# A change to a kernel

A Trainium2 kernel in raw Bass. Each change is traced through the code before it is run; then its result is given, and at the end why.

## The inputs

The reference program's inputs, by name, type and shape:

~~~text
x: float32 [8, 128, 512]
ctx_4096: float32 [8, 128, 512]
pos_BxS2: int32 [8, 128]
mask_BxSxS2_bk0: bool [8, 128, 128]
mask_Bx1x4096_ff1: float32 [8, 1, 512]
mask_BxSxS2_ik0: int32 [8, 128, 128]
L0_xattn_position_bias: float32 [32, 128, 128]
L0_xattn_ln_weight: float32 [512]
L0_xattn_w_q: float32 [4096, 512]
L0_xattn_w_k: float32 [4096, 512]
L0_xattn_w_v: float32 [4096, 512]
L0_xattn_w_out: float32 [512, 4096]
L0_ffn_W_base: float32 [512, 512]
L0_ffn_b_base: float32 [512]
L0_ffn_W_router: float32 [8, 512]
L0_ffn_b_router: float32 [8]
L0_ffn_lora_A: float32 [8, 512, 16]
L0_ffn_lora_B: float32 [8, 16, 512]
L1_xattn_Wq: float32 [64, 128]
L1_xattn_bq: float32 [64]
L1_xattn_Wk: float32 [64, 128]
L1_xattn_bk: float32 [64]
L1_xattn_Wv: float32 [64, 128]
L1_xattn_bv: float32 [64]
L1_xattn_Wo: float32 [128, 64]
L1_xattn_bo: float32 [128]
L1_ffn_weight: int8 [512, 512]
L1_ffn_weight_scales: float16 [512]
L1_ffn_bias: float16 [1, 512]
L2_xattn_Wq: float32 [512, 4096]
L2_xattn_Wk: float32 [512, 1024]
L2_xattn_Wv: float32 [512, 1024]
L2_xattn_Wo: float32 [4096, 512]
L2_ffn_w1: float32 [1376, 512]
L2_ffn_w2: float32 [1376, 512]
L2_ffn_w3: float32 [512, 1376]
L3_xattn_Wq: float32 [512, 4096]
L3_xattn_Wk: float32 [512, 1024]
L3_xattn_Wv: float32 [512, 1024]
L3_xattn_Wo: float32 [4096, 512]
L3_xattn_q_norm_w: float32 [128]
L3_xattn_k_norm_w: float32 [128]
L3_ffn_A_w: float32 [512, 512]
L3_ffn_B_w: float32 [512, 512]
L3_ffn_Wq_w: float32 [16, 512]
L3_ffn_keys: float32 [64, 16]
~~~

## The kernel

This version passes the check below. Parts that the changes do not touch are left out, as marked.

~~~python
import math
from contextlib import ExitStack
import numpy as np
import concourse.bass as bass
from concourse import mybir
F32 = mybir.dt.float32
F32R = mybir.dt.float32r
BF16 = mybir.dt.bfloat16
F16 = mybir.dt.float16
I32 = mybir.dt.int32
I8 = mybir.dt.int8
U8 = mybir.dt.uint8
# ... lines 13 to 15 left out
P = 128
NB = 8
D = 512
DC = D // P
NT = NB * P
BANK = 512
# ... lines 22 to 27 left out
NF4_BLOCK = 64
# ... lines 29 to 32 left out
class Steps:
    def __init__(self, engine, sem, base=0):
        self.engine, self.sem, self.base, self.n = engine, sem, base, 0
# ... lines 36 to 40 left out
class Stage:
    def __init__(self, nc, name):
        self.nc, self.name, self.ctx, self.sems = nc, name, ExitStack(), []
# ... lines 44 to 47 left out
    def sb(self, name, shape, dt=F32):
        return self.ctx.enter_context(self.nc.sbuf_tensor(f"{self.name}_{name}", shape, dt))
    def ps(self, name, shape, dt=F32):
# ... lines 51 to 55 left out
def mm3(nc, out, lhs, rhs, first=True, last=True):
    for i, (a, b) in enumerate(PASSES):
        ins = nc.tensor.matmul(out, lhs(a), rhs(b), start=first and i == 0, stop=last and i == 2)
    return ins
def load_stage(nc, x, ident, ctx_t, x_in, ident_in, ctxt_in):
    st = Stage(nc, "load")
# ... lines 62 to 64 left out
    with nc.Block() as block:
        @block.sync
        def _(sp):
            sp.dma_start(raw[:, :, :], ctxt_in.rearrange("(c p) t -> p c t", p=P)).then_inc(ctx_loaded, 16)
            sp.dma_start(x[:, :, :], x_in.rearrange("b t d -> t b d")).then_inc(loaded, 16)
            sp.dma_start(ident[:, :], ident_in).then_inc(loaded, 16)
            sp.wait_ge(loaded, 32)
        @block.scalar
        def _(act):
            act.wait_ge(ctx_loaded, 16)
            for c in range(DC):
                nc.scalar.activation(ctx_t[:, HI, c, :], raw[:, c, :], ACT.Copy).then_inc(hi_done, 1)
        @block.vector
        def _(dve):
            for c in range(DC):
                dve.wait_ge(hi_done, c + 1)
                nc.vector.tensor_tensor(ctx_t[:, LO, c, :], raw[:, c, :],
                                        ctx_t[:, HI, c, :].bitcast(F32), ALU.subtract).then_inc(lo_done, 1)
            dve.wait_ge(lo_done, DC)
    st.close()
class Norm:
    def __init__(self, st):
        self.stats = st.sb("stats", [P, NB, 6])
        self.mv = st.sb("mv", [P, NB, 2])
        self.var = st.sb("var", [P, NB])
        self.rstd = st.sb("rstd", [P, NB])
        self.half = st.sb("half", [P, 16])
        self.var_ready, self.rstd_ready = st.sem("var_ready"), st.sem("rstd_ready")
        self.half_set = st.sem("half_set")
# ... lines 94 to 110 left out
def norm_stage(nc, name, x, ident, h_t, lnw_in=None):
    st = Stage(nc, name)
# ... lines 113 to 201 left out
class Place:
    def __init__(self, g, per, n):
        self.before = g * per + n if n or not isinstance(g, int) else g * per
        self.through = g * per + (n + 1)
        self.slot = n % 2
        self.turn = g * (per // 2) + (n // 2 + 1)
        self.filled = n >= 2 or not isinstance(g, int) or g > 0
        self.last_but_one = g * per + (n - 1) if self.filled else None
class Plan:
    def __init__(self, name, hpg, own_kv=False, kvb=1, rope=False, qknorm=False, out_every=2, scale=1.0):
        self.name, self.hpg, self.own_kv, self.kvb = name, hpg, own_kv, kvb
        self.rope, self.qknorm, self.out_every, self.scale = rope, qknorm, out_every, scale
        self.groups = H // hpg
        self.kvh = hpg if own_kv else 1
        self.keys = kvb * P
        self.vcols = self.kvh * P
        self.v_per = BANK // self.vcols
        self.v_tiles = NB * kvb // self.v_per
        self.s_tiles = NB * self.keys // BANK
        self.b_per_s = NB // self.s_tiles
    def q_keys(self, head):
        return [("q", head, 0), ("q", head, 1)]
    def k_keys(self):
        if self.qknorm:
            return [("kt", t) for t in range(4)]
        return [("k", h, half) for h in range(self.kvh) for half in range(2)]
    def v_keys(self):
        return [] if self.qknorm else [("v", t) for t in range(self.v_tiles)]
# ... lines 230 to 239 left out
    def segment_a(self, j, last=False):
        q_next, _, kv_next = self.in_segment(j, last)
# ... lines 242 to 249 left out
    def a_order(self, last=False):
# ... lines 251 to 261 left out
    def segment_w(self, j, last=False):
        q = [("q", j + 3)] if not (last and j + 3 >= self.hpg) else []
        out = [("o", j)] + q if (j + 1) % self.out_every == 0 else q + [("o", j)]
# ... lines 265 to 267 left out
    def w_order(self, last=False):
        return [w for j in range(self.hpg) for w in self.segment_w(j, last)]
    def all_w(self):
        order = self.first_w()
        for g in range(self.groups):
            for kind, n, *slot in self.w_order(g == self.groups - 1):
# ... lines 274 to 310 stand in the diff
    def set_up_on_vector(self, dve):
        dve.sem_inc(self.t_used, 2)
        dve.sem_inc(self.done, 1)
    def load(self, act, column, blocks):
        cols = blocks * NF4_BLOCK
        act.dma_start(self.w[:, 0:cols], self.flat_in[:, bass.ds(column, cols)]).then_inc(self.loaded, 16)
# ... lines 317 to 345 stand in the diff
                act.wait_ge(self.v_ready, number + 1)
            act.wait_ge(self.t_used, m + 1)
            self.nc.scalar.activation(self.t[:, (15 * n + i - 1) % 2, 0:cols], self.w[:, 0:cols], ACT.Identity,
                                      bias=self.shifts[:, i - 1:i], scale=self.SCALE).then_inc(self.t_ready, 1)
# ... lines 350 to 358 stand in the diff
            if i == 0:
                steps = Steps(dve, self.own, number * 4)
                dve.wait_ge(self.loaded, number * 16 + 16)
                dve.wait_ge(self.done, number + 1)
                steps.mark(nc.vector.tensor_reduce(top, w_blocks, AX.X, ALU.max, apply_absolute_value=True))
                steps.wait()
                steps.mark(nc.vector.tensor_scalar(inv, top, 0.0, None, ALU.is_equal))
                steps.wait()
                steps.mark(nc.vector.tensor_tensor(inv, inv, top, ALU.add))
                steps.wait()
                steps.mark(nc.vector.reciprocal(inv, inv))
                steps.wait()
# ... lines 371 to 377 stand in the diff
                                        ALU.mult).then_inc(self.done, 1)
                continue
# ... lines 380 to 383 left out
            t = self.t[:, (15 * n + i - 1) % 2, 0:cols]
            if i == 1:
                dve.wait_ge(self.stored, number * 16 + 16)
                ins = nc.vector.tensor_scalar(acc, t, c, 0.0, inner, outer)
            else:
                dve.wait_ge(self.t_used, m + 2)
# ... lines 390 to 402 stand in the diff
                    nf4=None):
    st = Stage(nc, plan.name)
    hpg, keys, kvh, kvb = plan.hpg, plan.keys, plan.kvh, plan.kvb
    rope, qknorm = plan.rope, plan.qknorm
    masked, biased = mask_in is not None, bias_in is not None
    bps, NS, NG = plan.b_per_s, plan.s_tiles, plan.groups
# ... lines 409 to 417 left out
    kt = st.sb("kt", [P, kvh, 2, NB * keys], F32R)
    v = st.sb("v", [P, 2, NB * kvb, plan.vcols], F32R)
    prob = st.sb("prob", [P, 2, NB, keys])
    pt = st.sb("pt", [P, 2, 2, BANK], F32R)
    ot = st.sb("ot", [P, plan.out_every, 2, NT], F32R)
    top = st.sb("top", [P, 2, NB])
    shift = st.sb("shift", [P, 2, NB])
# ... lines 425 to 442 stand in the diff
    if rope:
        cos, sin = rope_sb
# ... lines 445 to 473 left out
    rounding = Rounding(nc, st, *nf4, NG) if nf4 else None
    def side_steps(engine, emit_name, g, last):
# ... lines 476 to 482 stand in the diff
    n_first_ms, n_group_ms = len(plan.ms_of(plan.first_a())), len(plan.ms_of(plan.a_order()))
    n_first_rot, n_group_rot = len(plan.rot_of(plan.first_a())), len(plan.rot_of(plan.a_order()))
    n_set = 1 + (3 if qknorm else 0)
    class Orders:
        def __init__(self, g=None, last=False):
            first = g is None
            self.a_keys = plan.first_a() if first else plan.a_order(last)
            w_keys = plan.first_w() if first else plan.w_order(last)
            at = 0 if first else g
            def places(keys, first_n, group_n):
                return {k: Place(at, group_n, i + (0 if first else first_n)) for i, k in enumerate(keys)}
            fa, ga = plan.first_a(), plan.a_order()
            self.a = places(self.a_keys, len(fa), len(ga))
            self.hi = places(plan.hi_of(self.a_keys), len(plan.hi_of(fa)), len(plan.hi_of(ga)))
            self.ms = places(plan.ms_of(self.a_keys), len(plan.ms_of(fa)), len(plan.ms_of(ga)))
            self.rot = places(plan.rot_of(self.a_keys), len(plan.rot_of(fa)), len(plan.rot_of(ga)))
            self.w = places(w_keys, n_first_w, n_group_w)
# ... lines 500 to 503 left out
    with nc.Block() as block:
        @block.sync
        def _(sp):
# ... lines 507 to 509 left out
            if masked:
                sp.dma_start(words, mask_in.rearrange("b q k -> q b k")).then_inc(mask_loaded, 16)
# ... lines 512 to 524 left out
            def group(g, last):
                w = Orders(g, last).w
                for j in range(hpg):
                    for key in plan.segment_w(j, last):
                        load_piece(w[key])
                    if biased and plan.in_segment(j, last)[0]:
                        sp.wait_ge(bias_ready, g * hpg + (j + 1))
# ... lines 532 to 534 left out
        def _(pool):
# ... lines 536 to 583 left out
            if not masked:
                nc.gpsimd.memset(inv[:, :, :], 0.0).then_inc(pool_set, 1)
            else:
                pool.wait_ge(mask_loaded, 16)
                nc.gpsimd.tensor_scalar(neg[:, :, :], mask, 0.0, NEG, ALU.is_equal, ALU.mult).then_inc(pool_set, 1)
# ... lines 589 to 607 left out
            def group(g, last):
                o = Orders(g, last)
                steps = Steps(pool, pool_own, g * n_group_w + n_first_w)
                for j in range(hpg):
                    q_next, score_next, kv_next = plan.in_segment(j, last)
# ... lines 613 to 617 left out
                    before = 1 if rope and (j + 1) % plan.out_every == 0 else 0 if rope else 2
                    pieces = plan.segment_w(j, last)
                    for n, key in enumerate(pieces + [None]):
# ... lines 621 to 627 left out
                        if key[0] == "o" and plan.out_every == 2 and j % 2 == 0:
                            if j > 0:
                                pool.wait_ge(a_ready, o.a["o", j - 1, NB - 1].through)
                            elif not (isinstance(g, int) and g == 0):
                                pool.wait_ge(a_ready, g * n_group_a + (n_first_a - len(plan.v_keys())))
# ... lines 633 to 647 left out
        def _(pe):
# ... lines 649 to 685 left out
            def values(o):
                for key in plan.v_keys():
                    out = tile_of_a(o.a[key])
                    for i in range(plan.v_per):
                        n = key[1] * plan.v_per + i
                        b, src = n // kvb, (ctx_t, h_t)[n % kvb]
                        for c in range(DC):
                            ins = mm3(nc, out[:, i * plan.vcols:(i + 1) * plan.vcols],
                                      lambda p: src[:, p, c, b * P:(b + 1) * P],
                                      lambda p: wv[:, p, c, :, :], c == 0, c == DC - 1)
                    ins.then_inc(a_ready, 1)
# ... lines 697 to 714 left out
            def weighed(j, head, n):
                col = (j if plan.own_kv else 0) * P
                pe.wait_ge(o_used, head * 2 + (n + 1))
                for t in range(n * NS // 2, (n + 1) * NS // 2):
                    pe.wait_ge(t_used, head * NS + (t + 3))
                    for i in range(bps):
                        b = t * bps + i
                        for s in range(kvb):
                            cols = slice((i * kvb + s) * P, (i * kvb + s + 1) * P)
# ... lines 724 to 763 left out
            def group(g, last):
                o = Orders(g, last)
                for j in range(hpg):
                    head = g * hpg + j
                    q_next, score_next, kv_next = plan.in_segment(j, last)
# ... lines 769 to 834 left out
                    if kv_next and not qknorm:
                        pe.wait_ge(split_done, o.w["v", 1, kvh - 1].through)
                        values(o)
            body(pe, group)
        @block.scalar
        def _(act):
# ... lines 841 to 843 left out
            def query_hi(o, head, half):
                cols, key = slice(half * BANK, (half + 1) * BANK), ("q", head, half)
                if rope:
                    rotated_hi(o, key, qt[:, head % 2, HI, cols])
                    return
                if qknorm:
                    act.wait_ge(a_ready, o.a[key].through)
                    nc.scalar.activation(q2[:, cols], pa[:, o.a[key].slot, :], ACT.Square).then_inc(sq_done, 1)
                hi(o, key, qt[:, head % 2, HI, cols])
            def rotated_hi(o, key, dst):
                tile = key[2] + (2 if key[0] == "k" else 0)
                act.wait_ge(rot_sum, o.rot[key].through)
                nc.scalar.activation(dst, rot[:, tile, 0, :], ACT.Copy).then_inc(rot_hi, 1)
# ... lines 857 to 863 stand in the diff
                n = key[1]
                if key[0] == "kt":
# ... lines 866 to 870 left out
                nc.scalar.activation(kn[:, n // 2 % 2, n % 2 * 2:n % 2 * 2 + 2, :], src[:, :, 0, :], ACT.Copy)
                nc.scalar.activation(v[:, HI, 2 * n:2 * n + 2, :], src[:, :, 1, :], ACT.Copy).then_inc(a_hi, 1)
# ... lines 873 to 879 stand in the diff
                if masked:
                    act.wait_ge(shift_ready, head + 1)
                for t in tiles:
                    if not masked:
                        act.wait_ge(shift_ready, head * NS + (t + 1))
                    for i in range(bps):
                        b = t * bps + i
                        src, scale = prob[:, slot, b, :], plan.scale
                        if not masked:
                            src, scale = pscore[:, t % 2, i * keys:(i + 1) * keys], qsc[:, slot, b:b + 1]
                        ins = nc.scalar.activation(prob[:, slot, b, :], src, ACT.Exp, bias=shift[:, slot, b:b + 1],
# ... lines 891 to 896 left out
            def weighed_hi(j, head, n):
                act.wait_ge(o_ready, head * 2 + (n + 1))
                nc.scalar.activation(ot[:, j % plan.out_every, HI, n * BANK:(n + 1) * BANK], pout[:, n, :],
# ... lines 900 to 915 left out
            def group(g, last):
                o = Orders(g, last)
                side = side_steps(act, "scalar", g, last)
                for j in range(hpg):
                    head = g * hpg + j
                    q_next, score_next, kv_next = plan.in_segment(j, last)
# ... lines 922 to 924 left out
                    if NS == 4:
# ... lines 926 to 937 left out
                        if kv_next:
                            for key in plan.joint_keys():
                                joint_hi(o, key)
                                if key == ("kt", 2):
                                    exps((j + 1) % 2, head + 1, (0, 1))
                            exps((j + 1) % 2, head + 1, (2, 3))
                        continue
                    if not kv_next:
                        side("exps", j)
                    if score_next and not kv_next:
                        exps((j + 1) % 2, head + 1, (0, 1))
                    side("queries", j)
                    if q_next and (kv_next or not rope):
                        query_hi(o, j + 2, 0)
                    side("weighed", j)
                    weighed_hi(j, head, 0)
                    weighed_hi(j, head, 1)
                    if q_next and rope and not kv_next:
                        query_hi(o, j + 2, 0)
                    if kv_next:
                        keys_hi(o, side)
                    side("queries_1", j)
                    if q_next:
                        query_hi(o, j + 2, 1)
# ... lines 962 to 971 stand in the diff
        def _(dve):
            def lo(o, key, dst, hi_part, scale=None):
# ... lines 974 to 980 left out
            def rotate(o, key):
                half = key[2]
                tile, cols = half + (2 if key[0] == "k" else 0), slice(half * BANK, (half + 1) * BANK)
                src = pa[:, o.a[key].slot, :]
                dve.wait_ge(a_ready, o.a[key].through)
                parts = o.rot[key[0], key[1], 0].before
                if not isinstance(parts, int) or parts:
                    dve.wait_ge(rot_lo, parts)
                nc.vector.tensor_tensor(rot[:, tile, 0, :], src, cos[:, cols], ALU.mult)
                nc.vector.tensor_tensor(rot[0:64, tile, 1, :], src[64:128, :], sin[0:64, cols], ALU.mult)
                ins = nc.vector.tensor_tensor(rot[64:128, tile, 1, :], src[0:64, :], sin[64:128, cols], ALU.mult)
# ... lines 992 to 998 left out
            def query_lo(o, head, half):
                if rope:
                    rotate(o, ("q", head, half))
                else:
                    cols = slice(half * BANK, (half + 1) * BANK)
                    lo(o, ("q", head, half), qt[:, head % 2, LO, cols], qt[:, head % 2, HI, cols])
            def rotated_query_lo(o, head, half):
                cols = slice(half * BANK, (half + 1) * BANK)
                rotated_lo(o, ("q", head, half), qt[:, head % 2, LO, cols], qt[:, head % 2, HI, cols])
            def keys_lo(o, side=None):
                if rope:
                    for key in plan.k_keys():
# ... lines 1011 to 1017 stand in the diff
                n = key[1]
                if key[0] == "kt":
                    cols = slice(n * BANK, (n + 1) * BANK)
                    lo(o, key, kt[:, 0, LO, cols], kt[:, 0, HI, cols], kw[:, :])
# ... lines 1022 to 1032 left out
                dve.wait_ge(rs_ready, o.ms["kn", t].through)
                nc.vector.tensor_tensor(kn[:, t % 2, :, :], kn[:, t % 2, :, :],
                                        krs[:, t, :, None].broadcast_to([P, 4, P]), ALU.mult).then_inc(kn_ready, 1)
# ... lines 1036 to 1042 stand in the diff
            def shifts(slot, head, tiles, steps):
                if not masked:
                    for t in tiles:
                        bs = slice(t * bps, (t + 1) * bps)
                        dve.wait_ge(s_ready, head * NS + (t + 1))
                        steps.mark(nc.vector.reduce_max(top[:, slot, bs], pscore[:, t % 2, :].rearrange("p (b k) -> p b k", k=keys), AX.X))
                        steps.wait()
                        nc.vector.scalar_tensor_tensor(shift[:, slot, bs], top[:, slot, bs], -1.0, qsc[:, slot, bs],
                                                       ALU.mult, ALU.mult).then_inc(shift_ready, 1)
                    return
                if biased:
                    dve.wait_ge(bias_ready, head + 1)
                for t in range(NS):
                    bs = slice(t * bps, (t + 1) * bps)
                    dve.wait_ge(s_ready, head * NS + (t + 1))
                    add = bias[:, bs, :] if biased else neg[:, bs, :]
                    nc.vector.tensor_tensor(prob[:, slot, bs, :], pscore[:, t % 2, :].rearrange("p (b k) -> p b k", k=keys),
                                            add, ALU.add).then_inc(s_used, 1)
                dve.wait_ge(s_used, head * NS + NS)
                steps.mark(nc.vector.reduce_max(top[:, slot, :], prob[:, slot, :, :], AX.X))
# ... lines 1063 to 1065 left out
                nc.vector.tensor_scalar(shift[:, slot, :], top[:, slot, :], -plan.scale, None, ALU.mult).then_inc(shift_ready, 1)
            def inverse(slot, head, steps, halves=(0, 1)):
                if NS == 4:
                    for half in halves:
                        bs = slice(half * 4, half * 4 + 4)
                        dve.wait_ge(exp_done, head * NS + 2 * (half + 1))
                        nc.vector.reciprocal(inv[:, slot, bs], total[:, slot, bs]).then_inc(inv_ready, 1)
                    return
                dve.wait_ge(exp_done, head + 1)
                if not biased:
                    nc.vector.reciprocal(inv[:, slot, :], total[:, slot, :]).then_inc(inv_ready, 1)
# ... lines 1077 to 1079 left out
                nc.vector.tensor_tensor(inv[:, slot, :], inv[:, slot, :], valid[:, slot, :], ALU.mult).then_inc(inv_ready, 1)
# ... lines 1081 to 1084 left out
            def weighed_lo(j, head, n):
                dve.wait_ge(o_hi, head * 2 + (n + 1))
                cols = slice(n * BANK, (n + 1) * BANK)
# ... lines 1088 to 1131 left out
            def group(g, last):
                o = Orders(g, last)
                side = side_steps(dve, "vector", g, last)
                steps = Steps(dve, own, g * own_group + own_first)
                for j in range(hpg):
                    head = g * hpg + j
                    q_next, score_next, kv_next = plan.in_segment(j, last)
# ... lines 1139 to 1184 left out
                    else:
# ... lines 1186 to 1193 left out
                        if kv_next:
                            next_shifts((0, 1))
                            side("exps", j)
                        elif q_next and rope:
                            rotated_query_lo(o, j + 2, 0)
                    if out_now:
                        dve.wait_ge(a_used, o.a["o", j, 0].before)
                        if NS == 4 and kv_next:
# ... lines 1202 to 1209 left out
                        if score_next and (NS == 4 or kv_next):
                            inverse((j + 1) % 2, head + 1, steps, (1,) if NS == 4 else (0, 1))
                        for b in range(4, NB):
                            add_output(o, j, (b,))
                            side("outputs", j, 4)
                    elif q_next and rope:
# ... lines 1216 to 1221 stand in the diff
    st.close()
MAX_POS = 512
ROOT_SCALE = float(P) ** -0.25
def rope_stage(nc, cos, sin, pos_in, iota_in, tables_in):
    st = Stage(nc, "rope")
    pos_i = st.sb("pos_i", [P, NT], I32)
# ... lines 1228 to 1235 left out
        st.sem(n) for n in ("loaded", "own", "split_done", "hot_ready", "made", "copied"))
# ... lines 1237 to 1281 left out
def ffn0_stage(nc, x, ident, h_t, base_in, side_in, lora_b_in, b_base_in, b_router_in):
    st = Stage(nc, "f0")
    SIDE = E0 * R0 + E0
# ... lines 1285 to 1287 left out
    side = st.sb("side", [P, 2, DC, SIDE], F32R)
# ... lines 1289 to 1423 left out
PH = 8
# ... lines 1425 to 1428 left out
    st = Stage(nc, name)
# ... lines 1430 to 1444 left out
def patch_attention_stage(nc, x, h, ident, ctx_in, mask_in, wqk_in, wv_in, wo_in, bqk_in, flag_in, bv_in, bo_in):
    st = Stage(nc, "a1")
# ... lines 1447 to 1455 left out
    mask = st.sb("mask", [P, 2, D])
# ... lines 1457 to 1466 left out
    top = st.sb("top", [P, 2, PH])
# ... lines 1468 to 1505 left out
    with nc.Block() as block:
        @block.sync
        def _(sp):
# ... lines 1509 to 1516 left out
            def load_mask(b, slot, sem):
                sp.dma_start(mask[:, slot, :], mask_in[bass.ds(b, 1), :].broadcast_to([P, D])).then_inc(sem, 16)
            def load(b, slot):
                load_mask(b, slot, loaded[slot])
                sp.dma_start(ctx[:, slot, :], ctx_in[bass.ds(b, 1), :, :].rearrange("o p n -> p (o n)")
                             ).then_inc(loaded[slot], 16)
# ... lines 1523 to 1658 left out
        def _(act):
# ... lines 1660 to 1664 left out
            def queries_hi(b, slot):
                for t in range(2):
                    act.wait_ge(pj_ready, b * PJ + (t + 3))
                    nc.scalar.activation(qp[:, slot, HI, t, :], pj[:, t, :], ACT.Identity, bias=bqk[:, t:t + 1]).then_inc(q_hi, 1)
# ... lines 1669 to 1738 left out
        def _(dve):
# ... lines 1740 to 1754 left out
            def keys(b, slot, steps):
# ... lines 1756 to 1770 left out
            def values(b):
                dve.wait_ge(pj_ready, b * PJ + 5)
                wait(dve, vp_ready, b)
                vt = pj[:, 0, 0:NP * DK].rearrange("p (s n) -> p s n", n=DK)
                nc.vector.tensor_tensor(v32[:, :, :], vt, bv[:, None, :].broadcast_to([P, NP, DK]), ALU.add).then_inc(v_ready, 1)
                dve.wait_ge(v_ready, b + 1)
                dve.sem_inc(pj_used, 1)
# ... lines 1778 to 1805 left out
            first = steps.n
# ... lines 1807 to 1844 left out
def ffn1_stage(nc, x, h, ident_bf, weight_in, scales_in, bias_in):
    st = Stage(nc, "f1")
    words = st.sb("words", [P, DC, D // 4], I32)
    w = st.sb("w", [P, DC, D], BF16)
    ws = st.sb("ws", [P, D], F16)
    bias = st.sb("bias", [P, D], F16)
    top = st.sb("top", [P, NB])
    scale = st.sb("scale", [P, NB])
    inv = st.sb("inv", [P, NB])
    step = st.sb("step", [P, 2, D])
# ... lines 1855 to 1862 left out
    with nc.Block() as block:
        @block.sync
        def _(sp):
            sp.dma_start(words[:, :, :], weight_in.rearrange("(c p) n -> p c n", p=P)).then_inc(loaded, 16)
            sp.dma_start(ws[:, :], scales_in.rearrange("(o n) -> o n", o=1).broadcast_to([P, D])).then_inc(loaded, 16)
            sp.dma_start(bias[:, :], bias_in.broadcast_to([P, D])).then_inc(loaded, 16)
        @block.scalar
        def _(act):
            act.wait_ge(loaded, 48)
            nc.scalar.activation(w[:, :, :], words[:, :, :].bitcast(I8), ACT.Copy).then_inc(w_ready, 1)
# ... lines 1873 to 1899 left out
        def _(dve):
# ... lines 1901 to 1908 left out
            for b in range(NB):
# ... lines 1910 to 1913 left out
                nc.vector.tensor_scalar(q[:, b, :], step[:, b % 2, :], -128.0, None, ALU.max).then_inc(q_ready, 1)
# ... lines 1915 to 1926 left out
def ffn2_stage(nc, x, ident, h_t, rounded):
    st = Stage(nc, "f2")
# ... lines 1929 to 1932 left out
    cols = st.sb("cols", [P, 2, DC, P])
# ... lines 1934 to 1943 left out
        st.sem(n) for n in ("tr_ready", "tr_hi", "tr_used", "g_ready", "silu_done", "a_done", "g_used",
                            "a_hi", "a_lo", "d_ready", "d_used", "own"))
    turns = [(n, min(n * P, NH2 - P)) for n in range(HC2)]
    with nc.Block() as block:
        @block.sync
        def _(sp):
            def load(start, slot):
                sp.dma_start(rows[:, slot, 0, :], w1[bass.ds(start, P), :]).then_inc(loaded[slot], 16)
                sp.dma_start(rows[:, slot, 1, :], w2[bass.ds(start, P), :]).then_inc(loaded[slot], 16)
                sp.dma_start(cols[:, slot, :, :], w3[:, bass.ds(start, P)].rearrange("(c p) h -> p c h", p=P)
                             ).then_inc(loaded[slot], 16)
# ... lines 1955 to 2059 left out
def ffn3_stage(nc, x, ident, h_t, a_in, b_in, router_in, keys_in):
    st = Stage(nc, "f3")
# ... lines 2062 to 2067 left out
    keys = st.sb("keys", [RD3, 2, E3], F32R)
    q = st.sb("q", [RD3, 2, NT], F32R)
    s = st.sb("s", [P, NB, E3])
    left = st.sb("left", [P, NB, E3])
# ... lines 2072 to 2075 left out
    inv = st.sb("inv", [P, NB])
# ... lines 2077 to 2087 left out
    with nc.Block() as block:
# ... lines 2089 to 2146 left out
        def _(act):
# ... lines 2148 to 2151 left out
            for b in range(NB):
                nc.scalar.activation(s[:, b, :], s[:, b, :], ACT.Exp, bias=shift[:, b:b + 1]).then_inc(exp_done, 1)
# ... lines 2154 to 2160 left out
        def _(dve):
# ... lines 2162 to 2168 left out
            nc.vector.tensor_tensor(keys[:, LO, :], raw_k[:, :], keys[:, HI, :].bitcast(F32), ALU.subtract).then_inc(small_split, 1)
            for half in range(2):
                dve.wait_ge(q_hi, half + 1)
                cols = slice(half * BANK, (half + 1) * BANK)
                nc.vector.tensor_tensor(q[:, LO, cols], pq[0:RD3, :], q[:, HI, cols].bitcast(F32), ALU.subtract).then_inc(q_lo, 1)
# ... lines 2174 to 2223 left out
def store_stage(nc, x, out):
    st = Stage(nc, "store")
    stored = st.sem("stored")
    with nc.Block() as block:
        @block.sync
        def _(sp):
            sp.dma_start(out.rearrange("b t d -> t b d"), x[:, :, :]).then_inc(stored, 16)
            sp.wait_ge(stored, 16)
    st.close()
PLAN0 = Plan("a0", hpg=2, own_kv=True)
PLAN2 = Plan("a2", hpg=4, rope=True)
PLAN3 = Plan("a3", hpg=4, kvb=2, qknorm=True)
def pieces(plan, wq_t, wk_t, wv_t, wo_t):
# ... lines 2237 to 2247 left out
    return np.stack(out)
def rope_tables():
    inv_freq = (1.0 / np.float32(10000.0) ** (np.arange(0, P, 2, dtype=np.float32) / np.float32(P))).astype(np.float32)
    freqs = np.arange(MAX_POS, dtype=np.float32)[:, None] * inv_freq[None, :]
    both = np.concatenate([freqs, freqs], axis=1)
    sin = np.sin(both)
    sin[:, :P // 2] *= -1
    return np.stack([np.cos(both), sin]).astype(np.float32)
def program(nc, ins, out):
    rounded = nc.dram_tensor("nf4_rounded", (P, NF4_BLOCKS * NF4_BLOCK), F32, kind="Internal").ap()
    rounded_rows = rounded.rearrange("p n -> (p n)").rearrange("(r c) -> r c", c=D)
    with ExitStack() as ctx:
        def sb(name, shape, dt=F32):
            return ctx.enter_context(nc.sbuf_tensor(name, shape, dt))
        x = sb("x", [P, NB, D])
        ident = sb("ident", [P, P])
        ctx_t = sb("ctx_t", [P, 2, DC, NT], F32R)
        load_stage(nc, x, ident, ctx_t, ins["x"], ins["ident"], ins["ctxt"])
# ... lines 2266 to 2272 stand in the diff
            norm_natural_stage(nc, "n2", x, h)
            patch_attention_stage(nc, x, h, ident, ins["ctx"], ins["mask_f"], ins["a1_wqk"], ins["a1_wv"], ins["a1_wo"],
                                  ins["a1_bqk"], ins["a1_flag"], ins["a1_bv"], ins["a1_bo"])
            norm_natural_stage(nc, "n3", x, h)
            with nc.sbuf_tensor("ident_bf", [P, P], BF16) as ident_bf:
                made = Stage(nc, "ib")
                done = made.sem("done")
                with nc.Block() as block:
                    @block.vector
                    def _(dve):
                        nc.vector.tensor_copy(ident_bf[:, :], ident[:, :]).then_inc(done, 1)
                        dve.wait_ge(done, 1)
                made.close()
                ffn1_stage(nc, x, h, ident_bf, ins["f1_w"], ins["f1_scale"], ins["f1_bias"])
        with nc.sbuf_tensor("h_t1", [P, 2, DC, NT], F32R) as h_t:
# ... lines 2288 to 2294 stand in the diff
            attention_stage(nc, PLAN3, x, ident, ctx_t, h_t, ins["a3_w"], kq_norm_in=ins["a3_norm"])
            norm_stage(nc, "n7", x, ident, h_t)
            ffn3_stage(nc, x, ident, h_t, ins["f3_a"], ins["f3_b"], ins["f3_router"], ins["f3_keys"])
        store_stage(nc, x, out)
def host_layout(i):
    c = np.ascontiguousarray
    def spread(w):
        out = np.zeros((w.shape[1], 2, 4, ROWS), w.dtype)
        out[:, :, :, :DH] = w.T.reshape(w.shape[1], 2, 4, DH)
        return out.reshape(w.shape[1], 2 * P)
    flag = np.zeros((4, ROWS), np.float32)
    flag[:, DH] = 1
    bqk = np.concatenate([spread(i["L1_xattn_bq"][:, None]), spread(i["L1_xattn_bk"][:, None])], 1)
    nf4 = np.concatenate([i[f"L2_ffn_w{n}"].reshape(-1) for n in (1, 2, 3)]).reshape(P, -1)
    lora_a = i["L0_ffn_lora_A"].transpose(1, 0, 2).reshape(D, E0 * R0)
    return {
        "x": i["x"], "ctx": i["ctx_4096"], "ctxt": c(i["ctx_4096"].reshape(NT, D).T), "ident": np.eye(P, dtype=np.float32),
        "mask_bool": c(i["mask_BxSxS2_bk0"]).view(np.int32), "mask_i": i["mask_BxSxS2_ik0"],
# ... lines 2313 to 2315 left out
        "w_base": c(i["L0_ffn_W_base"].T), "f0_side": np.concatenate([lora_a, i["L0_ffn_W_router"].T], 1),
        "lora_b": c(i["L0_ffn_lora_B"].reshape(E0 * R0, D)), "b_base": i["L0_ffn_b_base"], "b_router": i["L0_ffn_b_router"],
        "a1_wqk": np.concatenate([spread(i["L1_xattn_Wq"]), spread(i["L1_xattn_Wk"])], 1),
        "a1_wv": c(i["L1_xattn_Wv"].T), "a1_wo": c(i["L1_xattn_Wo"].T), "a1_bqk": c(bqk.reshape(4, P).T),
        "a1_flag": c(flag.reshape(P, 1)), "a1_bv": i["L1_xattn_bv"], "a1_bo": i["L1_xattn_bo"],
# ... lines 2321 to 2327 stand in the diff
        "f3_keys": c(i["L3_ffn_keys"].T),
    }
def kernel(**inputs):
# ... lines 2331 to 2333 left out
    arrays, ins = {}, {}
    for name, a in host_layout({k: np.asarray(v) for k, v in inputs.items()}).items():
        arrays[f"in_{name}"] = np.ascontiguousarray(a)
        ins[name] = nc.dram_tensor(f"in_{name}", a.shape, mybir.dt.from_np(a.dtype), kind="ExternalInput").ap()
# ... lines 2338 to 2340 left out
~~~

## The check

Each version is built for the chip and then run in the instruction-level simulator with its race detector on. The run must end, and the outputs must be finite and agree with the reference within bounds. A version can fail by a data race, a semaphore race, a deadlock, NaN or inf, wrong values, a read of memory that it has not written, or a refusal by the build. The simulator fills memory that was never written with NaN and refuses most reads of bytes that still belong to an earlier tile.

## Change 1, to the kernel above

~~~diff
--- before.py
+++ after.py
@@ -274,37 +274,44 @@
                 order.append((kind, g + n, *slot) if slot else (kind, g * self.hpg + n))
         return order
 NF4_BLOCKS = 3 * NH2 * D // (P * NF4_BLOCK)
+NF4_STEPS = 17
+class Share:
+    def __init__(self, first, sizes, left, at):
+        self.first, self.sizes, self.left, self.at = first, sizes, left, at
+        assert sum(map(sum, at.values())) == NF4_STEPS * len(sizes) and left <= sizes[0]
+    def end(self, groups):
+        return self.first + (groups - 1) * sum(self.sizes) + self.left
+SHARE0 = Share(0, (5, 4), 3, {"weights": (0, 1), "exps": (3, 1), "queries": (0, 1), "weighed": (0, 1),
+                              "queries_1": (1, 2), "keys": (0, 8), "outputs": (0, 8), "values": (0, 8)})
+SHARE2 = Share(SHARE0.end(16), (5, 4, 4, 4), 1, {
+    "weights": (0, 1, 0, 1), "exps": (4, 4, 4, 3), "queries": (0, 1, 0, 1), "weighed": (0, 1, 0, 1),
+    "queries_1": (1, 2, 2, 2), "keys": (0, 0, 0, 4), "outputs": (0, 16, 0, 12), "values": (0, 0, 0, 8)})
+assert SHARE2.end(8) == NF4_BLOCKS
 class Rounding:
-    SIZES = (5, 4, 4, 4)
     SCALE = 2.0 ** 60
     zero = NF4_CODE.index(0.0)
-    STEPS = 17
-    AT = {"weights": (1, 2), "exps": (4, 2), "queries": (0, 2), "weighed": (1, 2), "queries_1": (2, 4),
-          "keys": (0, 16), "outputs": (0, 12), "values": (0, 20)}
-    def __init__(self, nc, st, flat_in, rounded, groups):
+    def __init__(self, nc, st, flat_in, rounded, share, groups):
         code = np.array(NF4_CODE, np.float32)
         bounds = ((code[:-1] + code[1:]) * np.float32(0.5)).astype(np.float32)
         above = np.nextafter(bounds, np.float32(np.inf))
         self.terms = [(float(above[i]), float(code[i])) if i < self.zero else (float(bounds[i]), float(code[i + 1]))
                       for i in range(15)]
-        assert sum(map(sum, self.AT.values())) == self.STEPS * len(self.SIZES)
-        self.nc, self.flat_in, self.rounded, self.groups = nc, flat_in, rounded, groups
-        cols = self.SIZES[0] * NF4_BLOCK
-        self.per_group = sum(self.SIZES)
-        self.left = NF4_BLOCKS - (groups - 1) * self.per_group
-        assert 0 < self.left <= self.SIZES[0]
+        self.nc, self.flat_in, self.rounded, self.groups, self.share = nc, flat_in, rounded, groups, share
+        self.sizes, self.per_group = share.sizes, sum(share.sizes)
+        cols = self.sizes[0] * NF4_BLOCK
         self.w = st.sb("nf_w", [P, cols])
         self.t = st.sb("nf_t", [P, 2, cols], BF16)
         self.acc = st.sb("nf_acc", [P, cols])
-        self.top = st.sb("nf_top", [P, self.SIZES[0]])
-        self.inv = st.sb("nf_inv", [P, self.SIZES[0]])
+        self.top = st.sb("nf_top", [P, self.sizes[0]])
+        self.inv = st.sb("nf_inv", [P, self.sizes[0]])
         self.shifts = st.sb("nf_shifts", [P, 15])
         (self.loaded, self.stored, self.shifts_set, self.own, self.v_ready, self.t_ready, self.t_used, self.done) = (
             st.sem(n) for n in ("nf_loaded", "nf_stored", "nf_shifts_set", "nf_own", "nf_v_ready", "nf_t_ready",
                                 "nf_t_used", "nf_done"))
     def piece(self, g, n, last):
-        before = sum(self.SIZES[:n])
-        return g * len(self.SIZES) + n, g * (self.per_group * NF4_BLOCK) + before * NF4_BLOCK, self.left if last else self.SIZES[n]
+        before = sum(self.sizes[:n])
+        column = g * (self.per_group * NF4_BLOCK) + (self.share.first + before) * NF4_BLOCK
+        return g * len(self.sizes) + n, column, self.share.left if last else self.sizes[n]
     def set_up_on_gpsimd(self):
         for i, (bound, _) in enumerate(self.terms):
             self.nc.gpsimd.memset(self.shifts[:, i:i + 1], -bound * self.SCALE).then_inc(self.shifts_set, 1)
@@ -317,29 +324,28 @@
     def set_up_on_scalar(self, act):
         act.wait_ge(self.shifts_set, 15)
         act.dma_start(self.acc[:, 0:NF4_BLOCK], self.flat_in[:, 0:NF4_BLOCK]).then_inc(self.stored, 16)
-        self.load(act, 0, self.SIZES[0])
+        self.load(act, self.share.first * NF4_BLOCK, self.sizes[0])
     def store(self, act, number, column, blocks):
         cols = blocks * NF4_BLOCK
         act.wait_ge(self.done, number + 2)
         act.dma_start(self.rounded[:, bass.ds(column, cols)], self.acc[:, 0:cols]).then_inc(self.stored, 16)
     def on_scalar(self, act, g, last, first, end):
         for step in range(first, end):
-            n, i = step // self.STEPS, step % self.STEPS
+            n, i = step // NF4_STEPS, step % NF4_STEPS
             number, column, blocks = self.piece(g, n, last)
-            m = g * (15 * len(self.SIZES)) + (15 * n + i - 1)
+            m = g * (15 * len(self.sizes)) + (15 * n + i - 1)
             cols = blocks * NF4_BLOCK
             if i == 0:
                 continue
-            if i == self.STEPS - 1:
+            if i == NF4_STEPS - 1:
                 if last:
                     self.store(act, number, column, blocks)
                     continue
                 act.wait_ge(self.t_ready, m)
-                if n + 1 < len(self.SIZES):
-                    self.load(act, self.piece(g, n + 1, False)[1], self.SIZES[n + 1])
+                if n + 1 < len(self.sizes):
+                    self.load(act, self.piece(g, n + 1, False)[1], self.sizes[n + 1])
                 else:
-                    after = g + 1
-                    self.load(act, after * (self.per_group * NF4_BLOCK), self.SIZES[0])
+                    self.load(act, self.piece(g + 1, 0, False)[1], self.sizes[0])
                 self.store(act, number, column, blocks)
                 continue
             if i == 1:
@@ -350,9 +356,9 @@
     def on_vector(self, dve, g, last, first, end):
         nc = self.nc
         for step in range(first, end):
-            n, i = step // self.STEPS, step % self.STEPS
+            n, i = step // NF4_STEPS, step % NF4_STEPS
             number, _, blocks = self.piece(g, n, last)
-            m = g * (15 * len(self.SIZES)) + (15 * n + i - 1)
+            m = g * (15 * len(self.sizes)) + (15 * n + i - 1)
             cols = blocks * NF4_BLOCK
             top, inv, acc = self.top[:, 0:blocks], self.inv[:, 0:blocks], self.acc[:, 0:cols]
             w_blocks = self.w[:, 0:cols].rearrange("p (b i) -> p b i", i=NF4_BLOCK)
@@ -371,7 +377,7 @@
                 nc.vector.tensor_tensor(w_blocks, w_blocks, inv[:, :, None].broadcast_to([P, blocks, NF4_BLOCK]),
                                         ALU.mult).then_inc(self.v_ready, 1)
                 continue
-            if i == self.STEPS - 1:
+            if i == NF4_STEPS - 1:
                 dve.wait_ge(self.t_used, m + 2)
                 acc_blocks = acc.rearrange("p (b i) -> p b i", i=NF4_BLOCK)
                 nc.vector.tensor_tensor(acc_blocks, acc_blocks, top[:, :, None].broadcast_to([P, blocks, NF4_BLOCK]),
@@ -390,13 +396,13 @@
                 ins = nc.vector.scalar_tensor_tensor(acc, t, c, acc, inner, outer)
             ins.then_inc(self.t_used, 1)
     def finish(self, act):
-        act.wait_ge(self.stored, (len(self.SIZES) * (self.groups - 1) + 2) * 16)
+        act.wait_ge(self.stored, (len(self.sizes) * (self.groups - 1) + 2) * 16)
 class SideSteps:
     def __init__(self, emit, engine, g, last):
         self.emit, self.engine, self.g, self.last, self.at = emit, engine, g, last, 0
     def __call__(self, count):
         end = self.at + count
-        limit = Rounding.STEPS if self.last else end
+        limit = NF4_STEPS if self.last else end
         self.emit(self.engine, self.g, self.last, min(self.at, limit), min(end, limit))
         self.at = end
 def attention_stage(nc, plan, x, ident, ctx_t, h_t, pieces_in, mask_in=None, bias_in=None, rope_sb=None, kq_norm_in=None,
@@ -425,18 +431,13 @@
     total = st.sb("total", [P, 2, NB])
     inv = st.sb("inv", [P, 2, NB])
     if masked:
-        neg = st.sb("neg", [P, NB, P], BF16 if biased else F32)
-        if biased:
-            bias = st.sb("bias", [P, NB, P])
-        if mask_in.shape[2] == P:
-            words = st.sb("words", [P, NB, P], I32)[:, :, :]
-            mask = words
-        else:
-            words = bias[:, 0:2, :].rearrange("p b n -> p (b n)").bitcast(I32).rearrange("p (b w) -> p b w", b=NB)
-            mask = words.bitcast(U8)
+        neg = st.sb("neg", [P, NB, P], BF16)
+        words = prob[:, 1, :, 0:mask_in.shape[2]].bitcast(I32)
+        mask = words if mask_in.shape[2] == P else words.bitcast(U8)
         mask_loaded, s_used = st.sem("mask_loaded"), st.sem("s_used")
     if biased:
         bias_raw = st.sb("bias_raw", [P, 2, P])
+        bias = st.sb("bias", [P, NB, P])
         valid = st.sb("valid", [P, 2, NB])
         bias_loaded = [st.sem("bias_loaded0"), st.sem("bias_loaded1")]
         bias_ready = st.sem("bias_ready")
@@ -476,7 +477,7 @@
         if rounding is None:
             return lambda point, j, calls=1: None
         steps = SideSteps(rounding.on_scalar if emit_name == "scalar" else rounding.on_vector, engine, g, last)
-        return lambda point, j, calls=1: steps(Rounding.AT[point][j] // calls)
+        return lambda point, j, calls=1: steps(NF4_STEPS if point == "rest" else rounding.share.at[point][j] // calls)
     n_first_a, n_group_a = len(plan.first_a()), len(plan.a_order())
     assert n_first_a % 2 == 0 and n_group_a % 2 == 0 and len(plan.w_order()) % 2 == 0
     n_first_w, n_group_w = len(plan.first_w()), len(plan.w_order())
@@ -857,7 +858,7 @@
             def keys_hi(o, side=None):
                 for key in plan.k_keys():
                     if side:
-                        side("keys", 1, len(plan.k_keys()))
+                        side("keys", hpg - 1, len(plan.k_keys()))
                     dst = kt[:, key[1], HI, key[2] * BANK:(key[2] + 1) * BANK]
                     (rotated_hi if rope else hi)(o, key, dst)
             def joint_hi(o, key):
@@ -873,7 +874,7 @@
             def values_hi(o, side=None):
                 for key in plan.v_keys():
                     if side:
-                        side("values", 1, len(plan.v_keys()))
+                        side("values", hpg - 1, len(plan.v_keys()))
                     blocks = slice(key[1] * plan.v_per, (key[1] + 1) * plan.v_per)
                     hi(o, key, v[:, HI, blocks, :].rearrange("p b n -> p (b n)"))
             def exps(slot, head, tiles):
@@ -962,10 +963,13 @@
                     if kv_next:
                         side("exps", j)
                         exps((j + 1) % 2, head + 1, (0, 1))
+                    if (j + 1) % plan.out_every == 0:
                         for _ in range(4):
                             side("outputs", j, 4)
+                    if kv_next:
                         values_hi(o, side)
                 if rounding and last:
+                    side("rest", 0)
                     rounding.finish(act)
             body(act, group)
         @block.vector
@@ -1011,7 +1015,7 @@
                         rotate(o, key)
                 for key in plan.k_keys():
                     if side:
-                        side("keys", 1, len(plan.k_keys()))
+                        side("keys", hpg - 1, len(plan.k_keys()))
                     cols = slice(key[2] * BANK, (key[2] + 1) * BANK)
                     (rotated_lo if rope else lo)(o, key, kt[:, key[1], LO, cols], kt[:, key[1], HI, cols])
             def joint_lo(o, key, steps):
@@ -1036,7 +1040,7 @@
             def values_lo(o, side=None):
                 for key in plan.v_keys():
                     if side:
-                        side("values", 1, len(plan.v_keys()))
+                        side("values", hpg - 1, len(plan.v_keys()))
                     blocks = slice(key[1] * plan.v_per, (key[1] + 1) * plan.v_per)
                     lo(o, key, v[:, LO, blocks, :].rearrange("p b n -> p (b n)"),
                        v[:, HI, blocks, :].rearrange("p b n -> p (b n)"))
@@ -1216,6 +1220,8 @@
                         rotated_query_lo(o, j + 2, 1)
                     if kv_next:
                         values_lo(o, side)
+                if rounding and last:
+                    side("rest", 0)
                 assert last or steps.n == own_group, (steps.n, own_group)
             body(dve, group)
             dve.wait_ge(a_used, (NG - 1) * n_group_a + n_first_a + len(plan.a_order(True)))
@@ -2266,7 +2272,7 @@
         with nc.sbuf_tensor("h_t0", [P, 2, DC, NT], F32R) as h_t:
             norm_stage(nc, "n0", x, ident, h_t, ins["ln_w"])
             attention_stage(nc, PLAN0, x, ident, ctx_t, h_t, ins["a0_w"], ins["mask_bool"], ins["pos_bias"],
-                            nf4=(ins["nf4"], rounded))
+                            nf4=(ins["nf4"], rounded, SHARE0))
             norm_stage(nc, "n1", x, ident, h_t)
             ffn0_stage(nc, x, ident, h_t, ins["w_base"], ins["f0_side"], ins["lora_b"], ins["b_base"], ins["b_router"])
         with nc.sbuf_tensor("h_nat", [P, NB, D], F32) as h:
@@ -2288,7 +2294,8 @@
             with nc.sbuf_tensor("cos", [P, NT], F32) as cos, nc.sbuf_tensor("sin", [P, NT], F32) as sin:
                 rope_stage(nc, cos, sin, ins["pos"], ins["iota"], ins["rope"])
                 norm_stage(nc, "n4", x, ident, h_t)
-                attention_stage(nc, PLAN2, x, ident, ctx_t, h_t, ins["a2_w"], ins["mask_i"], rope_sb=(cos, sin))
+                attention_stage(nc, PLAN2, x, ident, ctx_t, h_t, ins["a2_w"], ins["mask_i"], rope_sb=(cos, sin),
+                                nf4=(ins["nf4"], rounded, SHARE2))
             norm_stage(nc, "n5", x, ident, h_t)
             ffn2_stage(nc, x, ident, h_t, rounded_rows)
             norm_stage(nc, "n6", x, ident, h_t)
@@ -2321,7 +2328,7 @@
         "f1_w": c(i["L1_ffn_weight"].T).view(np.int32), "f1_scale": i["L1_ffn_weight_scales"], "f1_bias": i["L1_ffn_bias"],
         "iota": c(np.arange(MAX_POS, dtype=np.float32).reshape(DC, P).T), "rope": rope_tables(),
         "a2_w": pieces(PLAN2, i["L2_xattn_Wq"], i["L2_xattn_Wk"], i["L2_xattn_Wv"], i["L2_xattn_Wo"]),
-        "nf4": np.pad(nf4, ((0, 0), (0, Rounding.SIZES[0] * NF4_BLOCK))),
+        "nf4": np.pad(nf4, ((0, 0), (0, SHARE2.sizes[0] * NF4_BLOCK))),
         "a3_w": pieces(PLAN3, i["L3_xattn_Wq"], i["L3_xattn_Wk"], i["L3_xattn_Wv"], i["L3_xattn_Wo"]),
         "a3_norm": np.stack([i["L3_xattn_q_norm_w"], i["L3_xattn_k_norm_w"]], 1),
         "f3_a": c(i["L3_ffn_A_w"].T), "f3_b": c(i["L3_ffn_B_w"].T), "f3_router": c(i["L3_ffn_Wq_w"].T),
~~~

### Trace

1. The diff, hunk by hunk.
   - `Rounding.SIZES`, `STEPS` and `AT` become `Share` objects `SHARE0` and `SHARE2` plus `NF4_STEPS`.
   - `piece`, the initial load, the next load, `m` and `finish` take sizes and a first column from the share. This touches nf_w, nf_t, nf_acc, all nf_ semaphores and DRAM `rounded`.
   - `neg` is always BF16; `words`/`mask` move onto `prob[:, 1]`; `bias` moves under `if biased`.
   - "keys" and "values" use index `hpg - 1`.
   - Scalar's "outputs" calls move from `kv_next` to every `out_every`-th segment.
   - A "rest" call is added on both engines.
   - PLAN2 gets a Rounding with 8 new semaphores and six new tensors.
   - Host padding uses `SHARE2.sizes[0]`, still 5.

2. Column coverage. SHARE0.end(16) = 0 + 15*9 + 3 = 138. SHARE2.end(8) = 138 + 7*17 + 1 = 258. H and NH2 are left out. The old pattern with 16 groups gives 15*17 + 3 = 258 when its left is 3, and the new assert demands 258. `NF4_BLOCKS = 3 * NH2 * D // (P * NF4_BLOCK)` is 258 for NH2 = 1376, a plausible value. PLAN0's last piece covers 135..137 and PLAN2's first piece starts at 138, so there is no gap or overlap.

3. Over-read of the final load. In PLAN2 group 6, piece 3, step 16, `self.piece(g + 1, 0, False)[1]` is block 138 + 119 = 257, and 5 blocks reach 262. The padded input ends at 258 + 5 = 263. PLAN0's equivalent reaches 140. In bounds.

4. Step totals.
   - SHARE0: 1+4+1+1+3+8+8+8 = 34 = 17*2.
   - SHARE2: 2+15+2+2+7+4+28+8 = 68 = 17*4.
   - Integer divisions, PLAN0: k_keys is 4 and 8//4 = 2; v_tiles is 8/2 = 4 and 8//4 = 2; outputs 8//4 = 2.
   - Integer divisions, PLAN2: k_keys is 2 and 4//2 = 2; v_per = 4, v_tiles = 2 and 8//2 = 4; outputs 16//4 = 4 and 12//4 = 3.
   - Nothing is lost to rounding.

5. Are "outputs" called equally often on both engines? Vector calls them under `if out_now` for b = 4..7, four times. Scalar now does so under `(j + 1) % plan.out_every == 0`, four times. In PLAN2, j = 1 is an output segment without `kv_next`, so the old scalar condition would have skipped 16 steps; the moved condition covers it. The definition of `out_now` is not printed.

6. Semaphores over pieces. `number = g * len(sizes) + n`.
   - PLAN0 group 1, piece 0: number 2, loaded wait 48, after the initial load and two more. Correct.
   - `own` base is 4*number with 4 marks per piece.
   - `m` advances 30 per group in PLAN0 and 60 in PLAN2, both even, so the slot `(15 * n + i - 1) % 2` continues to alternate across groups.
   - The last group runs one piece. Stores are len*(groups-1)+1, plus the set-up acc load: PLAN0 needs (2*15+2)*16 = 512 and PLAN2 (4*7+2)*16 = 480, as `finish` waits.

7. Can two loads or stores share a semaphore while in flight? The load at step 16 follows `t_ready >= m`, reached only once the piece's scalar reads are done; those needed v_ready, which followed the `loaded` wait. A store waits done number+2; vector got there through `stored >= number * 16 + 16`. One DMA per semaphore is in flight, which the Trainium skill's DMA page asks for, since only the full 16 means all data landed.

8. Last group. PLAN0: j=0 gives 3+1 = 4; j=1 gives 1+1+1+1+2 = 6, then 8 from outputs, clipped at 17. PLAN2: j=0 gives 5, j=1 gives 9, reaching 14; the first outputs call clips at 17. "rest" then emits min(at,17)..17, which is empty; if a point is skipped it fills in. It never indexes `share.at`, because of the `point == "rest"` test.

9. Could the moved scalar outputs deadlock in PLAN2 at j = 1? Scalar there waits for vector steps inside vector's output loop. Vector gets there through add_output, which needs PE's "o" tiles. Scalar has by then issued exps for the next head, `weighed_hi` and both `query_hi` halves, so nothing in the printed segment remains owed. At step 16 scalar waits for `done`, incremented in vector's same call; step 17 on vector waits for the load scalar has just issued. Step 1 of a piece waits v_ready from vector step 0, at the same point. In `keys_lo` both rotates precede the first `side("keys", ...)`, and scalar's side precedes `rotated_hi`, so that pair advances too. The remaining rope ordering on vector, lines 1139 to 1193, is not fully printed; whether each rotate stands ahead of the side point following scalar's `query_hi` cannot be settled here.

10. Mask in `prob[:, 1]`. Who writes these bytes before the pool read? `sp.dma_start(words, ...)` does, with `pool.wait_ge(mask_loaded, 16)` ahead of the read. Who overwrites them? `shifts` for head 1, slot 1. Head 0 uses slot 0, and its adds consume `neg` (PLAN2) or `bias` after `dve.wait_ge(bias_ready, head + 1)` (PLAN0). A correct read of `neg` already requires the pool instruction to be complete, and head 1's writes follow on the same vector queue; `exps` touches slot 1 only after shift_ready of head 1. The pool_set wait itself is in left-out lines, but the data dependence through `neg` predates the change.

11. Shapes. PLAN0 words: [128, 8, 32] int32 with row step 128 words; as U8, [128, 8, 128] with step 512 bytes and contiguous last dim. The DMA's source, "b q k -> q b k", has the same shape. Partitions stay in dim 0. The size-changing bitcast already had to scale a partition step; now it must scale a middle step as well. PLAN2's words are full-width and same-sized.

12. BF16 `neg` in PLAN2. It holds only 0 or NEG, and PLAN0 already held that NEG in BF16. Scale is 1.0 and masked entries still vanish in exp; a wholly masked row remains dominated by NEG provided NEG is large. NEG's value is left out. Vector reads BF16 beside PSUM scores, one PSUM input, which is legal.

13. Space. PLAN2 drops words (4096 bytes) and half of neg (2048), and adds 1280*3 + 20 + 20 + 60 = 3940. It shrinks. PLAN0 keeps its sizes.

14. `rounded` ordering. Both stages' scalar queues reach `finish` before stage end, and ffn2 reads after n5, so every block is stored before the first read.

15. Weighing. No fault is established. The riskiest access is the mask under `prob[:, 1]`, closed by head 1's writes following head 0's use of `neg` or `bias`. The residual risk is a deadlock in unseen rope ordering on vector. The forecast is that the version would pass.

Verdict before the run: it passes the check (chance of passing: 84 in 100).

### Result

The version passed the check.

## Why change 1 passed

A near version deadlocked:

~~~text
DeadlockException: Deadlock detected!
simulate(): machine quiescent with 7 timeline(s) still parked — deadlock:
  Core 0: ACT waits for DVE, DVE waits for ACT.
  The program has branches, so an instruction said to be still to come may never run.
  Core 0: ACT is stuck at I-16373 (FusedRegOps, just before kernel.py:354): a2_nf_v_ready (Sem131) is 4 and must be >= 5. DVE I-8801 (TensorTensor, kernel.py:377) adds 1 on each pass of its loop, and DVE is stuck in that loop at I-8782; 4 more instructions would add to it.
[cut]
~~~

From that version to this one:

~~~diff
--- before.py
+++ after.py
@@ -859,5 +859,5 @@
                 for key in plan.k_keys():
                     if side:
-                        side("keys", 1, len(plan.k_keys()))
+                        side("keys", hpg - 1, len(plan.k_keys()))
                     dst = kt[:, key[1], HI, key[2] * BANK:(key[2] + 1) * BANK]
                     (rotated_hi if rope else hi)(o, key, dst)
@@ -875,5 +875,5 @@
                 for key in plan.v_keys():
                     if side:
-                        side("values", 1, len(plan.v_keys()))
+                        side("values", hpg - 1, len(plan.v_keys()))
                     blocks = slice(key[1] * plan.v_per, (key[1] + 1) * plan.v_per)
                     hi(o, key, v[:, HI, blocks, :].rearrange("p b n -> p (b n)"))
@@ -1016,5 +1016,5 @@
                 for key in plan.k_keys():
                     if side:
-                        side("keys", 1, len(plan.k_keys()))
+                        side("keys", hpg - 1, len(plan.k_keys()))
                     cols = slice(key[2] * BANK, (key[2] + 1) * BANK)
                     (rotated_lo if rope else lo)(o, key, kt[:, key[1], LO, cols], kt[:, key[1], HI, cols])
@@ -1041,5 +1041,5 @@
                 for key in plan.v_keys():
                     if side:
-                        side("values", 1, len(plan.v_keys()))
+                        side("values", hpg - 1, len(plan.v_keys()))
                     blocks = slice(key[1] * plan.v_per, (key[1] + 1) * plan.v_per)
                     lo(o, key, v[:, LO, blocks, :].rearrange("p b n -> p (b n)"),
~~~

The schedule holds only if both engines run all `NF4_STEPS * len(sizes)` = 68 side steps in each non-last PLAN2 group, because `SideSteps` restarts `at` at 0 for each group. The rule comes from the code. `SHARE2` puts "keys" and "values" in its last entry, `(0, 0, 0, 4)` and `(0, 0, 0, 8)`, so `side("keys", hpg - 1, ...)` and `side("values", hpg - 1, ...)` must read index 3.

The near version reads index 1, which is 0 for both. Its group stops after 68 - 4 - 8 = 56 steps, five into the fourth piece (51 to 55). Step 67, which multiplies by `top`, raises `done`, loads group 1's first piece and stores, never runs on either engine. The assertion on `share.at` sums the table, not the calls, so it still holds.

The message fits: `a2_nf_v_ready` is 4, from group 0's four pieces, and ACT needs 5 for number 4. `loaded` has received 4 * 16 = 64 while `dve.wait_ge(self.loaded, number * 16 + 16)` needs 80; `done` is 4 and needs 5. DVE's wait at I-8782 is not named; likely it is the `loaded` wait, which comes first. With PLAN0, `hpg - 1` is 1, so index 1 was right there and in the kernel before the change.

On a chip. No chip run of this version is shown, and a pass in the simulator leaves that open.

The trace in hindsight. Step 4 came nearest: it recounts 34 and 68 and divides each entry by its calls, and the sums are right. It counts the tables, however, and never tests that "keys" and "values" are called with index 3 in PLAN2; step 1 only lists `hpg - 1`. That index is what the near version lacks, so the real risk was left unclosed.

One sentence of step 11 is false: before the change `words` was already a "p b w" view with a middle step of 32 words when `words.bitcast(U8)` was taken, so the bitcast scaled a middle step then too. Step 9 left the rope order on the vector engine open because those lines are left out, and step 5 noted that `out_now` is not printed; the pass settles both for the simulator. Step 10 rested on an unseen `pool_set` wait and step 12 on an unseen `NEG`; this run raised no fault in either.

To carry over. When side work spread over call points is reused with a different number of segments, sum the steps actually emitted per group, with the index each call passes, rather than only the table. One missing final step can withhold the next load and stop both engines.
